# A change to a kernel

A Trainium2 kernel in Tile for eight cores. Each change is traced through the code before it is run; then its result is given, and at the end why.

## The inputs

From the reference program:

~~~python
kernel_name = 'mk_vit_tower_postln_d1_tok_img256_r4_409163'
~~~

The reference program's inputs, by name, type and shape, before any split over the cores:

~~~text
x: bfloat16 [8, 64, 128, 64]
L0_tok_W: bfloat16 [64, 1152]
L0_ffn_router_w: bfloat16 [8, 64]
L0_ffn_w1: bfloat16 [8, 64, 64]
L0_ffn_b1: bfloat16 [8, 64]
L0_ffn_w2: bfloat16 [8, 64, 64]
L0_ffn_b2: bfloat16 [8, 64]
~~~

## The kernel

This version passes the check below.

~~~python
import math
from contextlib import ExitStack
import numpy as np
import concourse.bass as bass
from concourse import mybir
from concourse.libnrt import PhysicalAddress
from concourse.replica_groups import get_dma_mask_from_physical, logical_to_physical_core_id
F32 = mybir.dt.float32
BF = mybir.dt.bfloat16
AF = mybir.ActivationFunctionType
OP = mybir.AluOpType
AX = mybir.AxisListType
ALL = [list(range(8))]
C = 64
NT = 8
E = 8
OW = 65
VW = 66
NORM_FLOOR = 1e-24
LN_EPS = 1e-5
LN_SHIFT = 24
SYM = (1, 2, 3)
def input_shard_spec():
    return {"x": (("core_a", "core_b", "hbm"), None, None, None)}
def bc(ap, n):
    k = len(ap.shape)
    return ap.unsqueeze(k).to_broadcast([*ap.shape, n])
def dft_rows():
    import ml_dtypes
    p, f = np.arange(16), np.arange(9)
    ang = 2 * np.pi * np.outer(f, p) / 16
    d = np.concatenate([np.cos(ang), -np.sin(ang)]) / 4.0
    hi = d.astype(ml_dtypes.bfloat16)
    lo = (d - hi.astype(np.float64)).astype(ml_dtypes.bfloat16)
    rows = np.zeros((4, 32, 2, 16), ml_dtypes.bfloat16)
    rows[:, :18, 0], rows[:, :18, 1] = hi, lo
    return rows.reshape(128, 32)
def route(arm, rank, sender=None):
    chip = arm.logical - arm.logical % 8
    src = arm.pa.phys if sender is None else logical_to_physical_core_id(chip + sender)
    dst = logical_to_physical_core_id(chip + rank)
    pa = PhysicalAddress.from_phys(dst)
    return {"pid": pa.pnc, "routing_id": pa.rid}, get_dma_mask_from_physical(src, dst)
def kernel(tc, ins, outs):
    nc = tc.nc
    x, W = ins["x"], ins["L0_tok_W"]
    rw, w1, b1, w2, b2 = (ins["L0_ffn_" + k] for k in ("router_w", "w1", "b1", "w2", "b2"))
    out = outs[0]
    dft = nc.inline_tensor(dft_rows(), name="dft_rows")
    with (
        tc.tile_pool(name="const", bufs=1) as cp,
        tc.tile_pool(name="work", bufs=1) as wp,
        tc.tile_pool(name="e", bufs=6) as ep,
        tc.tile_pool(name="pss", bufs=2, space=bass.MemoryType.PSUM) as pss,
        tc.tile_pool(name="pso", bufs=1, space=bass.MemoryType.PSUM) as pso,
    ):
        nc.scalar.preload_act_table_set("natural_log_exp_and_others")
        wr = cp.tile([128, 16, C], BF, name="wr")
        wv = W[:, :].rearrange("(g d) (r c) -> g r d c", g=4, c=C)
        dsb = cp.tile([128, 2, 16], BF, name="dsb")
        nc.gpsimd.dma_start(out=dsb[:].rearrange("p a b -> p (a b)"), in_=dft[:, :])
        for g in range(4):
            (nc.sync if g % 2 == 0 else nc.scalar).dma_start(out=wr[32 * g : 32 * g + 18], in_=wv[g])
        xt = wp.tile([128, 72, C], BF, name="xt")
        for a, b in ((0, 24), (24, 48), (48, 72)):
            bb = min(b, 64)
            nc.sync.dma_start(out=xt[0:64, a:b, :], in_=x[0, :, a:b, :])
            nc.scalar.dma_start(out=xt[64:128, a:bb, :], in_=x[0, :, 64 + a : 64 + bb, :])
        w1d = cp.tile([128, E, C], BF, name="w1d")
        w1v = w1[:, :, :].rearrange("e d h -> d e h")
        w2p = cp.tile([128, 4, C], BF, name="w2p")
        b2s = cp.tile([8, C], BF, name="b2s")
        b1r = cp.tile([4, 128], BF, name="b1r")
        rwr = cp.tile([8, 2, C], BF, name="rwr")
        warm = cp.tile([128, 512], BF, name="warm")
        nc.vector.memset(warm[:], 0.0)
        eps = cp.tile([128, 1], F32, name="eps")
        nc.vector.memset(eps[:], LN_EPS * 2.0**LN_SHIFT)
        shift = cp.tile([128, 1], F32, name="shift")
        nc.vector.memset(shift[:], 0.5 * LN_SHIFT * math.log(2.0))
        vm = wp.tile([128, NT, VW], BF, name="vm")
        nc.vector.memset(vm[:, :, C : C + 1], 5.0)
        idt = cp.tile([128, 128], BF, name="idt")
        nc.gpsimd.memset(idt[:], 0.0)
        nc.gpsimd.affine_select(
            out=idt[:], in_=idt[:], compare_op=OP.not_equal, fill=1.0, base=0, pattern=[[-1, 128]], channel_multiplier=1
        )
        oacc = wp.tile([128, NT, OW], F32, name="oacc")
        nc.gpsimd.memset(oacc[:], 0.0)
        nc.gpsimd.dma_start(out=w1d[0:64], in_=w1v)
        nc.gpsimd.dma_start(out=w1d[64:128], in_=w1v)
        nc.gpsimd.dma_start(out=w2p[:], in_=w2[:, :, :].rearrange("(k e) h d -> (e h) k d", e=2))
        nc.gpsimd.dma_start(out=b2s[:], in_=b2[:, :])
        nc.gpsimd.dma_start(out=b1r[:], in_=b1[:, :].rearrange("(k e) h -> k (e h)", e=2))
        nc.gpsimd.dma_start(out=rwr[:, 0, :], in_=rw[:, :])
        nc.gpsimd.dma_start(out=rwr[:, 1, :], in_=rw[:, :])
        res2 = cp.tile([128, C], BF, name="res2")
        nc.gpsimd.tensor_add(out=res2[:], in0=idt[:, 0:64], in1=idt[:, 64:128])
        nc.gpsimd.tensor_scalar(out=res2[:], in0=res2[:], scalar1=2.0, scalar2=1.0, op0=OP.mult, op1=OP.mult)
        sel = cp.tile([8, E, C], BF, name="sel")
        nc.gpsimd.tensor_copy(sel[:], bc(idt[0:8, 0:8], C))
        def rsqrt(dst, src, bias=0.0):
            nc.scalar.activation(dst, src, AF.Ln, scale=float(2**LN_SHIFT), bias=bias)
            nc.scalar.activation(dst, dst, AF.Exp, scale=-0.5, bias=shift[:])
        h = wp.tile([128, NT, C], F32, name="h")
        f = wp.tile([128, NT, C], F32, name="f")
        ss = wp.tile([128, NT], F32, name="ss")
        rn = wp.tile([128, NT], F32, name="rn")
        mx = wp.tile([128, NT], F32, name="mx")
        negm = wp.tile([128, NT], F32, name="negm")
        em = wp.tile([128, NT], F32, name="em")
        sq = wp.tile([128, NT, C], F32, name="sq")
        vp = wp.tile([128, NT, OW], BF, name="vp")
        ftd = wp.tile([128, NT, 128], BF, name="ftd")
        def ks(ap, hf):
            return ap.rearrange("p (a k) d -> p a k d", a=2)[:, :, 2 * hf : 2 * hf + 2]
        def ks2(ap, hf):
            return ap.rearrange("p (a k) -> p a k", a=2)[:, :, 2 * hf : 2 * hf + 2]
        def keep_warm(n, tag="ro"):
            wps = pso.tile([128, 512], F32, name="wps", tag=tag)
            for _ in range(n):
                nc.tensor.matmul(wps[:], lhsT=warm[:, 0:128], rhs=warm[:], start=True, stop=True)
        weff = cp.tile([128, 16, C], BF, name="weff")
        xq = wp.tile([128, 8, 9, C], BF, name="xq")
        def fold():
            psw = [pss.tile([128, 2, 512], F32, name="psw", tag="s") for _ in range(2)]
            for d in range(16):
                for part in range(2):
                    for g in range(4):
                        rows = slice(32 * g, 32 * g + 18)
                        nc.tensor.matmul(
                            psw[g // 2][0:64, g % 2, d * 16 : d * 16 + 16],
                            lhsT=wr[rows, d, :],
                            rhs=dsb[rows, part, :],
                            start=(part == 0),
                            stop=(part == 1),
                        )
            for g2 in range(2):
                src = psw[g2][0:64, :, 0:256].rearrange("c g (d p) -> c p g d", p=16)
                for hf in range(2):
                    dst = weff[64 * hf : 64 * hf + 64, :, 32 * g2 : 32 * g2 + 32].rearrange(
                        "c p (g d) -> c p g d", g=2
                    )
                    if hf == 0 and g2 == 0:
                        nc.vector.tensor_copy(dst, src)
                    else:
                        nc.scalar.copy(dst, src)
        def regroup(m0, m1):
            if m1 == 9:
                nc.vector.tensor_copy(xt[64:128, 64:72, :], xt[64:128, 63:64, :].to_broadcast([64, 8, C]))
            nc.vector.tensor_copy(
                xq[:, :, m0:m1, :], xt[:, 8 * m0 : 8 * m1, :].rearrange("c (m q) v -> c q m v", q=8)
            )
        def embed(hf):
            psh = pss.tile([128, 2, 8, C], F32, name="psh", tag="s")
            for kk in range(2):
                for p in range(16):
                    for th in range(2):
                        rows = slice(th * 64, th * 64 + 64)
                        m0 = 2 * (2 * hf + kk) + p // 8
                        nc.tensor.matmul(
                            psh[:, th, kk, :],
                            lhsT=xq[rows, p % 8, m0 : m0 + 2, :].rearrange("c m v -> c (m v)"),
                            rhs=weff[rows, p, :],
                            start=(p == 0),
                            stop=(p == 15),
                        )
            return psh[:, :, 0:2, :]
        def square(hf, hp):
            nc.scalar.activation(ks(sq[:], hf), hp, AF.Square)
            nc.vector.reduce_sum(out=ks2(ss[:], hf), in_=ks(sq[:], hf), axis=AX.X)
            nc.vector.tensor_scalar_max(ks2(ss[:], hf), ks2(ss[:], hf), NORM_FLOOR)
            rsqrt(ks2(rn[:], hf), ks2(ss[:], hf))
        def normalize(hf, hp):
            nc.vector.tensor_mul(ks(vm[:, :, 0:C], hf), hp, bc(ks2(rn[:], hf), C))
            nc.scalar.copy(ks(h[:], hf), hp)
        def flip(hf):
            pst = pso.tile([128, 2, 2, 128], BF, name="pst", tag=("t", "y0")[hf])
            for th in range(2):
                for k in range(2):
                    for u in range(2):
                        nc.tensor.transpose(
                            pst[64 * u : 64 * u + 64, th, k, :], vm[:, 4 * th + 2 * hf + k, 0:C], idt[:]
                        )
            nc.vector.tensor_copy(
                ftd[:].rearrange("p (a k) d -> p a k d", a=2)[:, :, 2 * hf : 2 * hf + 2], pst[:]
            )
        got = [[wp.tile([128, 4 * OW], BF, name=f"got{b}{d}") for d in SYM] for b in range(2)]
        fr = [wp.tile([128, NT, 128], BF, name=f"fr{d}") for d in range(1, 5)]
        vr = [wp.tile([128, NT, VW], BF, name=f"vr{d}") for d in range(1, 5)]
        full = [wp.tile([128, 8, 4 * C], BF, name=f"full{b}") for b in range(2)]
        for b in range(2):
            nc.gpsimd.memset(full[b][:], 0.0)
        shared = [ap[:] for ap in (*fr, *vr, *got[0], *got[1], *full)]
        scope = ExitStack()
        cc = scope.enter_context(tc.collective(replica_groups=ALL, shared_outs=shared, sems=16))
        free = list(cc.sems)
        def exchange(*messages):
            sems = [free.pop(0) for _ in messages]
            for arm in tc.SwitchCoreId([mybir.EngineType.Pool], n=128):
                me = arm.logical % 8
                for sem, (away, dst, src) in zip(sems, messages):
                    target, mask = route(arm, (me + away) % 8)
                    cc.remote_dma(dst, src, remote_sem=sem, dma_engine_mask=mask, **target)
                for sem, (away, dst, _) in zip(sems, messages):
                    _, mask = route(arm, me, (me - away) % 8)
                    cc.wait_inc(sem, bin(mask).count("1"), acquire=[dst])
        def gather():
            messages = []
            for d in (1, 4, 2, 3):
                messages.append((8 - d, fr[d - 1][:].rearrange("p t n -> p (t n)"), ftd[:].rearrange("p t n -> p (t n)")))
                messages.append((8 - d, vr[d - 1][:].rearrange("p t w -> p (t w)"), vm[:].rearrange("p t w -> p (t w)")))
            exchange(*messages)
        negm4 = wp.tile([128, NT], F32, name="negm4")
        em4 = wp.tile([128, NT], F32, name="em4")
        vp4 = wp.tile([128, NT, OW], BF, name="vp4")
        ysave = [wp.tile([128, 4, OW], F32, name=f"ysave{d}") for d in SYM]
        part = [[wp.tile([128, 4 * OW], BF, name=f"part{b}{d}") for d in SYM] for b in range(2)]
        units, state, groups = [], {}, {}
        class Sums:
            def __init__(self, tag, c, members, close=None, more=0):
                self.tag, self.c, self.close = tag, c, close
                self.count, self.total, self.y = 0, 8 * len(members) + more, None
                for n in members:
                    groups[n] = self
            def add(self, o, lhsT, rhs):
                if self.y is None:
                    self.y = pso.tile([128, 4, OW], F32, name=self.tag, tag=self.tag)
                out = self.y[:].rearrange("p o w -> p (o w)") if o is None else self.y[:, o, :]
                nc.tensor.matmul(
                    out,
                    lhsT=lhsT,
                    rhs=rhs,
                    start=(self.count == 0),
                    stop=(self.count >= self.total - 4),
                    skip_group_check=True,
                )
                self.count += 1
                if self.count == self.total and self.close is not None:
                    self.close(self.y)
        def unit(d, t, c):
            units.append((d, ((t, c), (t + 1, c))))
            return len(units) - 1
        def qk(n):
            if n is None:
                return
            d, blocks = units[n]
            sc = pss.tile([128, 1024], F32, name="sc", tag="s")
            row, col = (fr[3] if d == 4 else ftd), (fr[d - 1] if d in SYM else ftd)
            for u, (t, c) in enumerate(blocks):
                rows = slice(64 * u, 64 * u + 64)
                nc.tensor.matmul(
                    sc[:, 512 * u : 512 * u + 512],
                    lhsT=row[rows, t, :],
                    rhs=col[rows, 4 * c : 4 * c + 4, :].rearrange("p q t -> p (q t)"),
                    start=True,
                    stop=True,
                )
            e = ep.tile([128, NT, 128], BF, name="e")
            ef = e[:].rearrange("p c t -> p (c t)")
            bias = negm4 if d == 4 else negm
            for u, (t, c) in enumerate(blocks):
                cols = slice(512 * u, 512 * u + 512)
                nc.scalar.activation(ef[:, cols], sc[:, cols], AF.Exp, bias=bias[:, t : t + 1])
            state[n] = [e, None]
        def columns(n):
            d, blocks = units[n]
            e = state[n][0]
            for u, (t, c) in enumerate(blocks):
                for o in range(4):
                    groups[n].add(o, e[:, 4 * u + o, :], (vp4 if d == 4 else vp)[:, t, :])
        def turn(n):
            e = state[n][0]
            tp = pso.tile([128, NT, 128], BF, name="tp", tag="t")
            for c in range(NT):
                nc.tensor.transpose(tp[:, c, :], e[:, c, :], idt[:])
            et = ep.tile([128, NT, 128], BF, name="et")
            nc.vector.tensor_copy(et[:], tp[:])
            state[n][1] = et
        late = []
        def rows_():
            if not late:
                return
            d, blocks = units[late[0]]
            et = state[late.pop()][1]
            ro = pso.tile([128, 2, OW], F32, name="ro", tag="ro")
            for u, (t, c) in enumerate(blocks):
                for o in range(4):
                    nc.tensor.matmul(
                        ro[:, u, :],
                        lhsT=et[:, 4 * u + o, :],
                        rhs=vr[d - 1][:, 4 * c + o, 0:OW],
                        start=(u == 0 and o == 0),
                        stop=(o == 3),
                        skip_group_check=True,
                    )
            for u, (t, c) in enumerate(blocks):
                nc.vector.scalar_tensor_tensor(
                    out=oacc[:, t, :], in0=ro[:, u, :], scalar=em[:, t : t + 1], in1=oacc[:, t, :], op0=OP.mult, op1=OP.add
                )
        def work(n):
            if units[n][0] in SYM:
                turn(n)
                rows_()
                columns(n)
                late.append(n)
            else:
                columns(n)
                rows_()
        def run(pairs, after, hooks):
            for i, (a, b) in enumerate(pairs):
                nxt = pairs[i + 1] if i + 1 < len(pairs) else after
                def hook(place):
                    for step in hooks.get((i, place), ()):
                        step()
                together = units[a][0] in SYM and units[b][0] in SYM
                qk(nxt[0])
                hook(0)
                if together:
                    qk(nxt[1])
                work(a)
                hook(1)
                if not together:
                    qk(nxt[1])
                hook(2)
                work(b)
                hook(3)
        b1t = cp.tile([128, 4], F32, name="b1t")
        rwt = cp.tile([128, 8], BF, name="rwt")
        u = wp.tile([128, NT, C], F32, name="u")
        h1 = wp.tile([128, NT, C], F32, name="h1")
        hl = wp.tile([128, NT, 2, C], BF, name="hl")
        stat6 = wp.tile([128, NT, 6], F32, name="stat6")
        mv = wp.tile([128, NT, 2], F32, name="mv")
        rstd = wp.tile([128, NT], F32, name="rstd")
        ht = [wp.tile([128, 512], BF, name=f"ht{b}") for b in range(2)]
        g = [wp.tile([128, 4, 512], BF, name=f"g{b}") for b in range(2)]
        g2 = [wp.tile([128, 4, 512], BF, name=f"g2{b}") for b in range(2)]
        lg = wp.tile([128, NT, E], F32, name="lg")
        top = wp.tile([128, NT, 8], F32, name="top")
        pr = wp.tile([128, NT, E], F32, name="pr")
        den = wp.tile([128, NT, E], F32, name="den")
        keep = wp.tile([128, NT, E], F32, name="keep")
        tot = wp.tile([128, NT], F32, name="tot")
        two = wp.tile([128, NT], F32, name="two")
        comb = wp.tile([128, NT, E], BF, name="comb")
        ct = [wp.tile([8, 512], BF, name=f"ct{b}") for b in range(2)]
        cen = wp.tile([128, NT, C], F32, name="cen")
        zo = wp.tile([128, 2, 4 * C], BF, name="zo")
        half = [slice(0, 4), slice(4, 8)]
        def small_weights():
            pt = pso.tile([128, 1024], BF, name="pt", tag="ro")
            nc.tensor.transpose(pt[:, 0:4], b1r[:], idt[0:4, 0:4])
            nc.tensor.transpose(pt[:, 4:12], rwr[:].rearrange("e r d -> e (r d)"), idt[0:8, 0:8])
            nc.vector.tensor_copy(b1t[:], pt[:, 0:4])
            nc.vector.tensor_copy(rwt[:], pt[:, 4:12])
        def send(b):
            exchange(*[(d, got[b][d - 1][:], part[b][d - 1][:]) for d in SYM])
        def combine(b, add):
            for d in SYM:
                add(None, idt[:], got[b][d - 1][:])
        def collect(b, y):
            nc.vector.tensor_add(out=oacc[:, half[b], :], in0=oacc[:, half[b], :], in1=y[:])
        def blend(b):
            s = half[b]
            nc.vector.tensor_mul(u[:, s], f[:, s], oacc[:, s, C : C + 1].to_broadcast([128, 4, C]))
            nc.vector.tensor_add(out=u[:, s], in0=u[:, s], in1=oacc[:, s, 0:C])
        def squares(b):
            for t in range(4 * b, 4 * b + 4):
                nc.scalar.activation(sq[:, t], u[:, t], AF.Square, accum_out=ss[:, t : t + 1])
        def floor(b):
            s = half[b]
            nc.vector.scalar_tensor_tensor(
                out=two[:, s], in0=oacc[:, s, C], scalar=NORM_FLOOR, in1=oacc[:, s, C], op0=OP.mult, op1=OP.mult
            )
            nc.vector.tensor_max(ss[:, s], ss[:, s], two[:, s])
        def stats(src, b):
            s = half[b]
            for t in range(4):
                nc.vector.bn_stats(out=stat6[:, 4 * b + t, :], in_=src[:, t, :])
            for t in range(4):
                nc.vector.bn_aggr(out=mv[:, 4 * b + t, :], in_=stat6[:, 4 * b + t, :])
        def residual(b):
            s = half[b]
            eng = nc.gpsimd if b == 0 else nc.vector
            eng.tensor_mul(u[:, s], u[:, s], bc(rn[:, s], C))
            eng.tensor_add(out=u[:, s], in0=u[:, s], in1=h[:, s])
        def center(src, b, eng=nc.vector):
            s = half[b]
            eng.tensor_sub(out=cen[:, s], in0=src, in1=mv[:, s, 0:1].to_broadcast([128, 4, C]))
        def scale_rows(b):
            s = half[b]
            eng = nc.gpsimd if b == 0 else nc.vector
            eng.tensor_mul(h1[:, s], cen[:, s], bc(rstd[:, s], C))
            eng.tensor_copy(hl[:, s, 0, :], h1[:, s])
            eng.tensor_sub(out=hl[:, s, 1, :], in0=h1[:, s], in1=hl[:, s, 0, :])
        def tokens(b):
            psx = pso.tile([128, 4, 128], BF, name="psx", tag="t")
            for t in range(4):
                nc.tensor.transpose(psx[:, t, :], hl[:, 4 * b + t].rearrange("p r d -> p (r d)"), idt[:])
            nc.vector.tensor_copy(
                ht[b][:].rearrange("p (t a v) -> p t a v", a=2, v=C),
                psx[:].rearrange("p t w -> p (t w)").rearrange("p (a t v) -> p t a v", a=2, v=C),
            )
        def route_in(b):
            s = half[b]
            psl = pso.tile([128, 4, E], F32, name="psl", tag="ro")
            for t in range(4):
                nc.tensor.matmul(
                    psl[:, t, :], lhsT=ht[b][:, t * 128 : t * 128 + 128], rhs=rwt[:], start=True, stop=True
                )
            nc.vector.tensor_copy(lg[:, s], psl[:])
            for t in range(4 * b, 4 * b + 4):
                nc.vector.max(out=top[:, t, :], in_=lg[:, t, :])
            nc.vector.tensor_sub(out=pr[:, s], in0=lg[:, s], in1=top[:, s, 0:1].to_broadcast([128, 4, E]))
            nc.vector.tensor_tensor(
                out=keep[:, s], in0=lg[:, s], in1=top[:, s, 1:2].to_broadcast([128, 4, E]), op=OP.is_ge
            )
        def route_exp(b):
            s = half[b]
            if b == 0:
                nc.scalar.activation(pr[:, s], pr[:, s], AF.Exp)
            else:
                nc.scalar.activation(pr[:, s], pr[:, s], AF.Tanh, scale=0.5)
        def route_out(b):
            s = half[b]
            if b == 1:
                nc.vector.tensor_scalar(
                    out=den[:, s], in0=pr[:, s], scalar1=-1.0, scalar2=1.0, op0=OP.mult, op1=OP.add
                )
                nc.vector.reciprocal(den[:, s], den[:, s])
                nc.vector.scalar_tensor_tensor(
                    out=pr[:, s], in0=pr[:, s], scalar=1.0, in1=den[:, s], op0=OP.add, op1=OP.mult
                )
            nc.vector.tensor_mul(keep[:, s], keep[:, s], pr[:, s])
            nc.vector.reduce_sum(out=tot[:, s], in_=pr[:, s], axis=AX.X)
            nc.vector.reduce_sum(out=two[:, s], in_=keep[:, s], axis=AX.X)
        def route_end(b):
            s = half[b]
            nc.vector.scalar_tensor_tensor(
                out=two[:, s], in0=tot[:, s], scalar=1e-12, in1=two[:, s], op0=OP.mult, op1=OP.max
            )
            nc.vector.reciprocal(two[:, s], two[:, s])
            nc.vector.tensor_mul(comb[:, s], keep[:, s], bc(two[:, s], E))
        def route_turn(b):
            psc = pso.tile([8, 4, 128], BF, name="psc", tag="t")
            for t in range(4):
                nc.tensor.transpose(psc[:, t, :], comb[:, 4 * b + t, :], idt[:])
            return psc
        def route_keep(b, psc):
            nc.vector.tensor_copy(ct[b][:], psc[:].rearrange("p t w -> p (t w)"))
        def hidden_in(b, kk):
            psg = pss.tile([128, 2, 512], F32, name="psg", tag="s")
            for i in range(2):
                k = 2 * kk + i
                nc.tensor.matmul(
                    psg[:, i, :],
                    lhsT=w1d[:, 2 * k : 2 * k + 2, :].rearrange("d e h -> d (e h)"),
                    rhs=ht[b][:],
                    start=True,
                    stop=True,
                )
            return psg
        def hidden_out(b, kk, psg, steps):
            for i in steps:
                k = 2 * kk + i
                nc.scalar.activation(g[b][:, k, :], psg[:, i, :], AF.Gelu, bias=b1t[:, k : k + 1])
        pb = [wp.tile([128, 4, 512], BF, name=f"pb{b}") for b in range(2)]
        def spread(b, kk, tags=None):
            if tags is None:
                psb = pss.tile([128, 2, 512], F32, name="psb", tag="s")
                dst = [psb[:, i, :] for i in range(2)]
            else:
                dst = [pso.tile([128, 512], F32, name="psb1", tag=tag)[:] for tag in tags]
            for i in range(2):
                k = 2 * kk + i
                nc.tensor.matmul(
                    dst[i],
                    lhsT=sel[:, 2 * k : 2 * k + 2, :].rearrange("d e h -> d (e h)"),
                    rhs=ct[b][:],
                    start=True,
                    stop=True,
                )
            return dst
        def keep_weights(b, kk, psb, i):
            nc.scalar.copy(pb[b][:, 2 * kk + i, :], psb[i])
        def weigh(b, k, eng, psb=None):
            src = pb[b][:, k, :] if psb is None else psb[k % 2]
            eng.tensor_mul(g2[b][:, k, :], g[b][:, k, :], src)
        def second(b, psy, steps):
            for n in steps:
                left, right = (
                    (g2[b][:, n], w2p[:, n, :]) if n < 4 else ((ht[b], res2[:]) if n == 4 else (ct[b], b2s[:]))
                )
                for t in range(4):
                    nc.tensor.matmul(
                        psy[:, t, :],
                        lhsT=left[:, t * 128 : t * 128 + 128],
                        rhs=right,
                        start=(n == 4 and t == 0),
                        stop=(n == steps[-1]),
                        skip_group_check=True,
                    )
        def final(b):
            nc.vector.tensor_mul(
                zo[:, b].rearrange("p (t d) -> p t d", d=C), cen[:, half[b]], bc(rstd[:, half[b]], C)
            )
        with tc.manual_schedule(
            engines={
                mybir.EngineType.PE,
                mybir.EngineType.Activation,
                mybir.EngineType.DVE,
                mybir.EngineType.Pool,
            }
        ):
            keep_warm(8)
            fold()
            regroup(0, 3)
            regroup(3, 6)
            keep_warm(4)
            hp0 = embed(0)
            regroup(6, 9)
            hp1 = embed(1)
            square(0, hp0)
            normalize(0, hp0)
            square(1, hp1)
            flip(0)
            keep_warm(4)
            normalize(1, hp1)
            nc.vector.tensor_mul(mx[:], ss[:], rn[:])
            nc.vector.scalar_tensor_tensor(
                out=negm[:], in0=mx[:], scalar=-1.0, in1=rn[:], op0=OP.mult, op1=OP.mult
            )
            nc.vector.tensor_copy(vm[:, :, C + 1 : C + 2], negm[:].unsqueeze(2))
            flip(1)
            keep_warm(2)
            nc.scalar.activation(em[:], negm[:], AF.Exp, scale=-1.0)
            nc.vector.tensor_mul(vp[:], vm[:, :, 0:OW], bc(em[:], OW))
            gather()
            t2 = (0, 2, 4, 6)
            light0 = [unit(0, t, 0) for t in t2] + [unit(4, t, 0) for t in t2]
            light1 = [unit(0, t, 1) for t in t2] + [unit(4, t, 1) for t in t2]
            Sums("y1", 0, light0, close=lambda y: collect(0, y))
            last = Sums("y1", 1, light1, more=3)
            def keep_second(d):
                return lambda y: nc.vector.tensor_copy(ysave[d - 1][:], y[:])
            def first_part(d):
                return lambda y: nc.vector.tensor_copy(part[0][d - 1][:], y[:].rearrange("p o w -> p (o w)"))
            def second_part(d):
                if d == 3:
                    return lambda y: nc.vector.tensor_copy(part[1][d - 1][:], y[:].rearrange("p o w -> p (o w)"))
                return lambda y: nc.vector.tensor_add(
                    out=part[1][d - 1][:],
                    in0=y[:].rearrange("p o w -> p (o w)"),
                    in1=ysave[d - 1][:].rearrange("p o w -> p (o w)"),
                )
            up = {d: [unit(d, t, 1) for t in (0, 2)] for d in SYM}
            left = {d: [unit(d, t, 0) for t in t2] for d in SYM}
            down = {d: [unit(d, t, 1) for t in (4, 6)] for d in SYM}
            for d in SYM:
                Sums("y0", 0, left[d], close=first_part(d))
            for d in (1, 2):
                Sums("y0", 1, up[d], close=keep_second(d))
                Sums("y0", 1, down[d], close=second_part(d))
            Sums("y0", 1, up[3] + down[3], close=second_part(3))
            sym0 = up[1] + left[1] + up[2] + left[2] + left[3] + up[3]
            sym1 = down[3] + down[1] + down[2]
            pairs = [(light0[0], light0[1])]
            pairs += list(zip(light0[2:], sym0[:6]))
            pairs += list(zip(sym0[6::2], sym0[7::2]))
            p2 = len(pairs)
            pairs += list(zip(light1[:6], sym1))
            pairs += [(light1[6], light1[7])]
            def opposite():
                small_weights()
                nc.vector.tensor_copy(negm4[:], vr[3][:, :, C + 1])
                nc.scalar.activation(em4[:], negm4[:], AF.Exp, scale=-1.0)
                nc.vector.tensor_mul(vp4[:], vr[3][:, :, 0:OW], bc(em4[:], OW))
            def scaled():
                nc.vector.tensor_mul(f[:], h[:], bc(rn[:], C))
                nc.vector.tensor_scalar(out=f[:], in0=f[:], scalar1=0.8, scalar2=1.0, op0=OP.mult, op1=OP.mult)
            def combine_first():
                y = pso.tile([128, 4, OW], F32, name="yc", tag="ro")
                for d in SYM:
                    nc.tensor.matmul(
                        y[:].rearrange("p o w -> p (o w)"),
                        lhsT=idt[:],
                        rhs=got[0][d - 1][:],
                        start=(d == SYM[0]),
                        stop=(d == SYM[-1]),
                    )
                collect(0, y)
            s0 = half[0]
            turned = []
            hooks = {
                (0, 0): [scaled],
                (1, 3): [opposite],
                (p2 - 2, 3): [lambda: send(0)],
                (p2, 1): [combine_first, lambda: blend(0)],
                (p2 + 1, 0): [lambda: squares(0)],
                (p2 + 2, 0): [lambda: floor(0)],
                (p2 + 2, 2): [lambda: rsqrt(rn[:, s0], ss[:, s0]), lambda: residual(0)],
                (p2 + 3, 1): [lambda: stats(u[:, s0], 0)],
                (p2 + 3, 2): [
                    lambda: rsqrt(rstd[:, s0], mv[:, s0, 1], bias=eps[:]),
                    lambda: center(u[:, s0], 0, nc.gpsimd),
                    lambda: scale_rows(0),
                ],
                (p2 + 5, 0): [lambda: tokens(0)],
                (p2 + 5, 1): [lambda: route_in(0)],
                (p2 + 5, 2): [lambda: route_exp(0)],
                (p2 + 5, 3): [lambda: send(1)],
                (p2 + 6, 0): [lambda: route_out(0), lambda: route_end(0)],
                (p2 + 6, 1): [lambda: turned.append(route_turn(0))],
                (p2 + 6, 2): [lambda: route_keep(0, turned[0])],
            }
            qk(pairs[0][0])
            qk(pairs[0][1])
            run(pairs, (None, None), hooks)
            combine(1, last.add)
            collect(1, last.y)
            blend(1)
            squares(1)
            floor(1)
            rsqrt(rn[:, half[1]], ss[:, half[1]])
            psb01 = spread(0, 1)
            psg01 = hidden_in(0, 1)
            psb00 = spread(0, 0, ("y0", "y1"))
            keep_weights(0, 1, psb01, 0)
            keep_weights(0, 1, psb01, 1)
            residual(1)
            stats(u[:, half[1]], 1)
            rsqrt(rstd[:, half[1]], mv[:, half[1], 1], bias=eps[:])
            psg00 = hidden_in(0, 0)
            center(u[:, half[1]], 1)
            scale_rows(1)
            hidden_out(0, 1, psg01, (0, 1))
            hidden_out(0, 0, psg00, (0,))
            weigh(0, 2, nc.gpsimd)
            weigh(0, 3, nc.gpsimd)
            tokens(1)
            route_in(1)
            route_exp(1)
            hidden_out(0, 0, psg00, (1,))
            psg10 = hidden_in(1, 0)
            psg11 = hidden_in(1, 1)
            hidden_out(1, 0, psg10, (0, 1))
            hidden_out(1, 1, psg11, (0, 1))
            nc.scalar.preload_act_table_set("natural_log_exp_and_others")
            route_out(1)
            route_end(1)
            psc = route_turn(1)
            weigh(0, 0, nc.vector, psb00)
            route_keep(1, psc)
            weigh(0, 1, nc.vector, psb00)
            psy = [pso.tile([128, 4, C], F32, name="psy", tag=("ro", "y0")[b]) for b in range(2)]
            second(0, psy[0], (4, 5))
            psb10 = spread(1, 0)
            psb11 = spread(1, 1)
            second(0, psy[0], (2, 3, 0, 1))
            second(1, psy[1], (4, 5))
            keep_weights(1, 1, psb11, 0)
            keep_weights(1, 1, psb11, 1)
            weigh(1, 0, nc.vector, psb10)
            stats(psy[0][:], 0)
            rsqrt(rstd[:, half[0]], mv[:, half[0], 1], bias=eps[:])
            weigh(1, 1, nc.vector, psb10)
            center(psy[0][:], 0)
            final(0)
            weigh(1, 2, nc.vector)
            weigh(1, 3, nc.vector)
            second(1, psy[1], (0, 1, 2, 3))
            stats(psy[1][:], 1)
            rsqrt(rstd[:, half[1]], mv[:, half[1], 1], bias=eps[:])
            center(psy[1][:], 1)
            final(1)
        for arm in tc.SwitchCoreId([mybir.EngineType.Pool], n=128):
            me = arm.logical % 8
            target, mask = route(arm, 0)
            total = sum(bin(route(arm, 0, r)[1]).count("1") for r in range(8))
            for b in range(2):
                cc.remote_dma(full[b][:, me, :], zo[:, b], remote_sem=free[b], dma_engine_mask=mask, **target)
            if me == 0:
                for b in range(2):
                    cc.wait_inc(free[b], total, acquire=[full[b][:]])
        scope.close()
        ov = out[:, :, :].rearrange("b (v h a t) d -> h a v b (t d)", v=64, h=2, a=2)
        for b in range(2):
            for a in range(2):
                eng = nc.sync if a == 0 else nc.scalar
                eng.dma_start(out=ov[b, a], in_=full[b][a * 64 : a * 64 + 64])
~~~

## The check

Each version is built for the chip and then run in the instruction-level simulator with its race detector on. The run must end, and the outputs must be finite and agree with the reference within bounds. A version can fail by a data race, a semaphore race, a deadlock, NaN or inf, wrong values, a read of memory that it has not written, or a refusal by the build. The simulator fills memory that was never written with NaN and refuses most reads of bytes that still belong to an earlier tile. Tile gives a tile its slot at its first write; tiles of one tag take their slots in the order in which the code first writes them, while other ready work may be reordered; a deadlock over slots is found when the kernel is built.

## Change 1, to the kernel above

~~~diff
--- before.py
+++ after.py
@@ -193,7 +193,7 @@
             nc.gpsimd.memset(full[b][:], 0.0)
         shared = [ap[:] for ap in (*fr, *vr, *got[0], *got[1], *full)]
         scope = ExitStack()
-        cc = scope.enter_context(tc.collective(replica_groups=ALL, shared_outs=shared, sems=16))
+        cc = scope.enter_context(tc.collective(replica_groups=ALL, shared_outs=shared, sems=17))
         free = list(cc.sems)
         def exchange(*messages):
             sems = [free.pop(0) for _ in messages]
@@ -207,8 +207,13 @@
                     cc.wait_inc(sem, bin(mask).count("1"), acquire=[dst])
         def gather():
             messages = []
+            for c in (1, 0):
+                to, own = (ap[:, 4 * c : 4 * c + 4, :].rearrange("p t n -> p (t n)") for ap in (fr[0], ftd))
+                messages.append((7, to, own))
             for d in (1, 4, 2, 3):
-                messages.append((8 - d, fr[d - 1][:].rearrange("p t n -> p (t n)"), ftd[:].rearrange("p t n -> p (t n)")))
+                if d > 1:
+                    to, own = (ap[:].rearrange("p t n -> p (t n)") for ap in (fr[d - 1], ftd))
+                    messages.append((8 - d, to, own))
                 messages.append((8 - d, vr[d - 1][:].rearrange("p t w -> p (t w)"), vm[:].rearrange("p t w -> p (t w)")))
             exchange(*messages)
         negm4 = wp.tile([128, NT], F32, name="negm4")
@@ -318,12 +323,21 @@
                 hook(0)
                 if together:
                     qk(nxt[1])
-                work(a)
-                hook(1)
-                if not together:
+                    turn(a)
+                    rows_()
+                    columns(a)
+                    columns(b)
+                    late.append(a)
+                    hook(1)
+                    turn(b)
+                    rows_()
+                    late.append(b)
+                else:
+                    work(a)
+                    hook(1)
                     qk(nxt[1])
-                hook(2)
-                work(b)
+                    hook(2)
+                    work(b)
                 hook(3)
         b1t = cp.tile([128, 4], F32, name="b1t")
         rwt = cp.tile([128, 8], BF, name="rwt")
@@ -382,9 +396,8 @@
                 nc.vector.bn_aggr(out=mv[:, 4 * b + t, :], in_=stat6[:, 4 * b + t, :])
         def residual(b):
             s = half[b]
-            eng = nc.gpsimd if b == 0 else nc.vector
-            eng.tensor_mul(u[:, s], u[:, s], bc(rn[:, s], C))
-            eng.tensor_add(out=u[:, s], in0=u[:, s], in1=h[:, s])
+            nc.vector.tensor_mul(u[:, s], u[:, s], bc(rn[:, s], C))
+            nc.vector.tensor_add(out=u[:, s], in0=u[:, s], in1=h[:, s])
         def center(src, b, eng=nc.vector):
             s = half[b]
             eng.tensor_sub(out=cen[:, s], in0=src, in1=mv[:, s, 0:1].to_broadcast([128, 4, C]))
@@ -592,14 +605,21 @@
                 collect(0, y)
             s0 = half[0]
             turned = []
+            psg = [None, None]
+            def start_hidden(kk):
+                psg[kk] = hidden_in(0, kk)
             hooks = {
                 (0, 0): [scaled],
-                (1, 3): [opposite],
+                (0, 1): [lambda: keep_warm(1)],
+                (0, 3): [lambda: keep_warm(1)],
+                (1, 1): [lambda: keep_warm(1)],
+                (2, 1): [opposite],
                 (p2 - 2, 3): [lambda: send(0)],
-                (p2, 1): [combine_first, lambda: blend(0)],
-                (p2 + 1, 0): [lambda: squares(0)],
-                (p2 + 2, 0): [lambda: floor(0)],
-                (p2 + 2, 2): [lambda: rsqrt(rn[:, s0], ss[:, s0]), lambda: residual(0)],
+                (p2, 2): [combine_first, lambda: blend(0)],
+                (p2, 3): [lambda: squares(0)],
+                (p2 + 1, 1): [lambda: floor(0)],
+                (p2 + 1, 2): [lambda: rsqrt(rn[:, s0], ss[:, s0])],
+                (p2 + 2, 1): [lambda: residual(0)],
                 (p2 + 3, 1): [lambda: stats(u[:, s0], 0)],
                 (p2 + 3, 2): [
                     lambda: rsqrt(rstd[:, s0], mv[:, s0, 1], bias=eps[:]),
@@ -611,37 +631,42 @@
                 (p2 + 5, 2): [lambda: route_exp(0)],
                 (p2 + 5, 3): [lambda: send(1)],
                 (p2 + 6, 0): [lambda: route_out(0), lambda: route_end(0)],
-                (p2 + 6, 1): [lambda: turned.append(route_turn(0))],
-                (p2 + 6, 2): [lambda: route_keep(0, turned[0])],
+                (p2 + 6, 2): [lambda: start_hidden(0), lambda: turned.append(route_turn(0))],
             }
             qk(pairs[0][0])
             qk(pairs[0][1])
             run(pairs, (None, None), hooks)
+            start_hidden(1)
+            hidden_out(0, 0, psg[0], (0, 1))
+            hidden_out(0, 1, psg[1], (0, 1))
+            nc.scalar.preload_act_table_set("natural_log_exp_and_others")
+            route_keep(0, turned[0])
+            psb00 = spread(0, 0, ("y0", "ro"))
             combine(1, last.add)
             collect(1, last.y)
             blend(1)
             squares(1)
+            psb01 = spread(0, 1)
+            weigh(0, 0, nc.vector, psb00)
             floor(1)
             rsqrt(rn[:, half[1]], ss[:, half[1]])
-            psb01 = spread(0, 1)
-            psg01 = hidden_in(0, 1)
-            psb00 = spread(0, 0, ("y0", "y1"))
-            keep_weights(0, 1, psb01, 0)
-            keep_weights(0, 1, psb01, 1)
+            weigh(0, 1, nc.vector, psb00)
             residual(1)
+            psy = [pso.tile([128, 4, C], F32, name="psy", tag=("y1", "y0")[b]) for b in range(2)]
+            second(0, psy[0], (4, 5, 0, 1))
             stats(u[:, half[1]], 1)
             rsqrt(rstd[:, half[1]], mv[:, half[1], 1], bias=eps[:])
-            psg00 = hidden_in(0, 0)
             center(u[:, half[1]], 1)
+            weigh(0, 2, nc.vector, psb01)
             scale_rows(1)
-            hidden_out(0, 1, psg01, (0, 1))
-            hidden_out(0, 0, psg00, (0,))
-            weigh(0, 2, nc.gpsimd)
-            weigh(0, 3, nc.gpsimd)
+            weigh(0, 3, nc.vector, psb01)
             tokens(1)
+            second(0, psy[0], (2, 3))
             route_in(1)
+            stats(psy[0][:], 0)
+            rsqrt(rstd[:, half[0]], mv[:, half[0], 1], bias=eps[:])
+            center(psy[0][:], 0)
             route_exp(1)
-            hidden_out(0, 0, psg00, (1,))
             psg10 = hidden_in(1, 0)
             psg11 = hidden_in(1, 1)
             hidden_out(1, 0, psg10, (0, 1))
@@ -649,24 +674,17 @@
             nc.scalar.preload_act_table_set("natural_log_exp_and_others")
             route_out(1)
             route_end(1)
+            second(1, psy[1], (4,))
             psc = route_turn(1)
-            weigh(0, 0, nc.vector, psb00)
+            final(0)
             route_keep(1, psc)
-            weigh(0, 1, nc.vector, psb00)
-            psy = [pso.tile([128, 4, C], F32, name="psy", tag=("ro", "y0")[b]) for b in range(2)]
-            second(0, psy[0], (4, 5))
             psb10 = spread(1, 0)
             psb11 = spread(1, 1)
-            second(0, psy[0], (2, 3, 0, 1))
-            second(1, psy[1], (4, 5))
+            second(1, psy[1], (5,))
             keep_weights(1, 1, psb11, 0)
             keep_weights(1, 1, psb11, 1)
             weigh(1, 0, nc.vector, psb10)
-            stats(psy[0][:], 0)
-            rsqrt(rstd[:, half[0]], mv[:, half[0], 1], bias=eps[:])
             weigh(1, 1, nc.vector, psb10)
-            center(psy[0][:], 0)
-            final(0)
             weigh(1, 2, nc.vector)
             weigh(1, 3, nc.vector)
             second(1, psy[1], (0, 1, 2, 3))
~~~

### Trace

1. The diff, hunk by hunk.
 - `sems=16` becomes `sems=17`.
 - `gather()` splits the d=1 transfer of `ftd` into `fr[0]` into two halves, c=1 then c=0, each 4 of 8 blocks.
 - `run()` gives `together` pairs the order turn(a), rows_, columns(a), columns(b), hook(1), turn(b), rows_. No hook(2) is called there. Other pairs keep their order. Tags "t", "ro", "y0" are touched.
 - `residual` uses DVE for both halves.
 - Hooks: three `keep_warm(1)` on tag "ro"; `opposite` moves from (1, 3) to (2, 1); `combine_first`, `blend`, `squares`, `floor`, `rsqrt`, `residual` move; `route_keep(0)` leaves and `start_hidden(0)` arrives.
 - The tail is reordered: `psb00` on ("y0", "ro"), `psy` on ("y1", "y0"), no `keep_weights` for b=0, DVE `weigh` straight from PSUM.

2. Semaphores. Does 17 match the pops? The gather takes 2 halves + 4 `vr` + 3 `fr` (d = 4, 2, 3) = 9. Two `send` calls take 3 each, 6 in all. The end uses `free[0]` and `free[1]`. The total is 9 + 6 + 2 = 17. Each semaphore has one message per receiver, except the final two, which wait for the sum over eight senders. Closed by the count.

3. The halves. `fr[0][:, 4:8, :]` and `fr[0][:, 0:4, :]` each flatten to [128, 512] bf16, and source and destination use the same slice. Together they cover all 8 blocks. The reader is `col[rows, 4 * c : 4 * c + 4, :]` with d=1, which lies inside one half, and `acquire=[dst]` names that half. `ap`, `c` and `d` are consumed at the unpacking, so no late binding arises. Closed.

4. `together` pairs and the lost hook(2). The place-2 hooks sit at p2, p2+1, p2+2, p2+3, p2+5 and p2+6. With 18 units in `sym0`, p2 = 1 + 6 + 6 = 13. Pairs 13 to 18 have a light first member and pair 19 is light with light, so none is `together`. No hook is dropped. `late` holds at most one entry at each `rows_`: a is appended after the first pop, popped after turn(b), then b is appended. PE runs columns(b) before turn(b), and the DVE closing copy is queued in the same place. The "t" copy of a precedes tp of b. No cycle.

5. `opposite` at (2, 1). It writes `negm4`, `em4` and `vp4`. Who reads them first? `qk` has `bias = negm4 if d == 4 else negm`, and `columns` uses `vp4` for d == 4.
 The list: `light0 = [unit(0, t, 0) for t in t2] + [unit(4, t, 0) for t in t2]`, so indices 0 to 3 are d=0 and indices 4 to 7 are d=4.
 The pairs: pairs[0] = (light0[0], light0[1]); pairs[1] = (light0[2], sym0[0]); pairs[2] = (light0[3], sym0[1]); pairs[3] = (light0[4], sym0[2]).

6. `run` by hand.
 - i=0: nxt = pairs[1]; `qk(light0[2])`, d=0, bias `negm`.
 - i=1: nxt = pairs[2]; `qk(light0[3])`, d=0, bias `negm`. At place 3 the old version ran `opposite`; the new table has no entry (1, 3).
 - i=2: nxt = pairs[3]; the first statement of the body is `qk(nxt[0])` = `qk(light0[4])`, d=4. It emits two Exp activations with `bias=bias[:, t : t + 1]`, t = 0 and 1, from `negm4`. Only then come hook(0), `work(light0[3])` and hook(1), which calls `opposite`.
 So two ACT instructions read `negm4[:, 0]` and `negm4[:, 1]` before `nc.vector.tensor_copy(negm4[:], vr[3][:, :, C + 1])` is traced.

7. Can something else supply those bytes or reorder the write? `negm4` is a tile of its own in `wp` with bufs=1, and its only writer is the copy in `opposite`. No memset touches it. Dependencies are recorded in the order traced, so the later copy becomes a write after a read, not a producer. The block is `manual_schedule` over PE, Activation, DVE and Pool, and the Trainium skill states that ScalarE's queue is strict FIFO. Within the ACT stream the Exp stands before `em4`'s activation from `opposite`. The bias is therefore read from memory that the kernel has not written, on every core and every schedule. `vp4` is safe by comparison: `columns(light0[4])` runs at i=3, after `opposite`.

8. Other moved hooks. `combine_first` at (p2, 2) follows `rows_` of up[3]'s second unit, so `oacc` half 0 is complete; later rows have t = 4 to 7. `squares` (p2, 3) follows `blend`; `floor`, `rsqrt`, `residual`, `stats` follow in that order. `keep_warm(1)` reuses "ro" before any `rows_` has popped a unit, and its tile has no readers. These close.

9. Tail slots. "ro": `psb00[1]` is read by `weigh(0, 1)` before `route_in(1)`. "y0": `psb00[0]` is read by `weigh(0, 0)` before `psy[1]`. "y1": `last.y` is read by `collect(1, last.y)` before `psy[0]`. "t": `turned[0]` is read by `route_keep` before `tokens(1)`. "s": `psg[0]` is drained by Gelu before `psb01`, `psg[1]` before `psg10`, `psb01` by `weigh(0, 2)` and `weigh(0, 3)` before `psg11`. No cycle. DVE `weigh` has one PSUM input and one SBUF input, which is legal.

10. Operands in `second(0, psy[0], (4, 5, 0, 1))`: `ht[0]` and `ct[0]` are written, and the bank's first matmul carries start through n == 4. The split with (2, 3) accumulates on the same bits. Closed.

11. Weighing. The semaphore total, the split halves, the new pair order and the slots hold. The one fault found is `negm4`, read by `qk(light0[4])` at the head of i=2 while its writer moved to (2, 1). It is certain and early. The simulator's NaN fill would poison the Exp if the read were let through, but the read of unwritten memory itself comes first. The forecast is a failure by a read of memory never written.

Verdict before the run: it reads memory that it has not written, or goes out of bounds (chance of passing: 3 in 100).

### Result

The version read memory that it had not written, or went out of bounds.

~~~text
concourse.bass_interp.WorkerFailure: Worker process crashed during simulation: 1 (exit code 1), 2 (exit code 1), 3 (exit code 1), 4 (exit code 1), 5 (exit code 1), 6 (exit code 1), 7 (exit code 1), 8 (exit code 1)
Worker 1 raised RuntimeError: Attempt to read data for sbuf tensor negm4_189 (id: 50) accessed memory that's uninitialized
(The other workers' errors are in this exception's `raised`, and on stderr.)
~~~

## Trying a fix

Steps 5 to 7 found this fault: the message's uninitialized `negm4_189` is the tile `negm4`, read as bias by `qk(light0[4])`. A repair must trace the `negm4` copy of `opposite` before that call; (1, 3) is the last hook before it, so only this entry goes back.

~~~diff
--- before.py
+++ after.py
@@ -614,5 +614,5 @@
                 (0, 3): [lambda: keep_warm(1)],
                 (1, 1): [lambda: keep_warm(1)],
-                (2, 1): [opposite],
+                (1, 3): [opposite],
                 (p2 - 2, 3): [lambda: send(0)],
                 (p2, 2): [combine_first, lambda: blend(0)],
~~~

Place 3 of pair 1 comes just before pair 2's `qk(nxt[0])`, so the copy into `negm4` becomes the producer of both Exp biases, and `vp4` stays ahead of `columns`. `small_weights` takes "ro" after warm tiles that nobody reads. The semaphore count stays 17. The remaining risk is a fault in the reordered tail that the early stop hid; its slots and producers were counted through without a cycle. Chance of passing: 88 in 100.

The patched version passed the check.

The pass confirms that tracing `opposite` at (1, 3) instead of (2, 1) cures the fault; the patched version was not run on a chip. It gives up the later place of all of `opposite`. The code shows another place: only the `negm4` copy has to come before the `qk`, and the rest could stay at (2, 1). No run tested the kept hunks one by one.

## Why change 1 failed

Tile orders accesses as the code traces them, so a copy traced after a read is a write after that read and cannot feed it. In the first kernel `opposite` at `(1, 3)` protected the same `qk`.

A chip would be harmed too: the code gives the columns no earlier writer, so these Exps would take whatever the SBUF bytes held as bias (not run).

The trace in hindsight. The forecast was right. Step 6 decided it, with step 7 excluding any other writer. Recounted: 4 + 2 + 4 + 2 + 4 + 2 = 18 units in `sym0`, p2 = 1 + 6 + 6 = 13, and 9 + 6 + 2 = 17 semaphores, as steps 2 and 4 say.

Step 9 holds in "`psg[0]` is drained by Gelu before `psb01`, `psg[1]` before `psg10`, `psb01` by `weigh(0, 2)` and `weigh(0, 3)` before `psg11`": tag "s" has two slots, so `psg10` follows `psg[1]` and `psg11` follows `psb01` in slot order.

Step 4 is false in one entry: it lists p2+2 among the place-2 hooks, but change 1 removed `(p2 + 2, 2)` and put `residual` at `(p2 + 2, 1)`; its conclusion holds, because no remaining place-2 hook falls on a `together` pair. The patched version's pass, with all other hunks kept, settles the doubts closed in steps 2 to 4 and 8 to 10 for the simulator only.

To carry over. When a hook that fills a tile is moved within a software-pipelined loop, find the trip that prefetches the first consumer, here `qk(nxt[0])` one trip ahead, and check that the writer is traced before it.
